# A change to a kernel

A Trainium2 kernel in raw Bass. Each change is traced through the code before it is run; then its result is given, and at the end why.

## The inputs

From the reference program:

~~~python
kernel_name = 'mk_metaformer_d2_conv_nchw96_r2_c54151'
~~~

The reference program's inputs, by name, type and shape:

~~~text
x: float32 [16, 48, 64, 64]
L0_conv_dw_w: float32 [4, 48, 1, 3, 3]
L0_conv_dw_b: float32 [4, 48]
L0_conv_pw_w: float32 [4, 48, 48, 1, 1]
L0_conv_pw_b: float32 [4, 48]
L0_conv_router_w: float32 [4, 48]
L0_conv_router_b: float32 [4]
L0_ffn_W1: float32 [192, 48]
L0_ffn_b1: float32 [192]
L0_ffn_W2: float32 [48, 192]
L0_ffn_b2: float32 [48]
L1_conv_ln_w: float32 [48]
L1_conv_ln_b: float32 [48]
L1_conv_in_w: float32 [4, 192, 48]
L1_conv_conv_w: float32 [4, 96, 4]
L1_conv_conv_b: float32 [4, 96]
L1_conv_xp_w: float32 [4, 38, 96]
L1_conv_dt_w: float32 [4, 96, 6]
L1_conv_dt_b: float32 [4, 96]
L1_conv_A_log: float32 [4, 96, 16]
L1_conv_Dp: float32 [4, 96]
L1_conv_out_w: float32 [4, 48, 96]
L1_ffn_W1: float32 [192, 48]
L1_ffn_b1: float32 [192]
L1_ffn_W2: float32 [48, 192]
L1_ffn_b2: float32 [48]
~~~

## The kernel

This version passes the check below. Parts that the changes do not touch are left out, as marked.

~~~python
from contextlib import ExitStack
import numpy as np
import concourse.bass as bass
from concourse import mybir
F32 = mybir.dt.float32
F16 = mybir.dt.float16
BF16 = mybir.dt.bfloat16
F8 = mybir.dt.float8e5
ALU = mybir.AluOpType
ACT = mybir.ActivationFunctionType
AXX = mybir.AxisListType.X
B, C, H, W = 16, 48, 64, 64
R = 2 * C
PX = H * W
PAIRS = B // 2
CH = 512
NCH = PX // CH
ROWS = CH // W
E = 4
TAPS = 9
HP = H + 2
HID = 4 * C
GRP = 32
GB = 4
NG = GRP // GB
ST = GRP * 2
QH = H // 2
L = QH * QH
DI = 2 * C
NS = 16
KC = 4
PADL = KC - 1
DG = 128 // NS
G = DI // DG
BLK = 32
NB = DI // BLK
GPB = BLK // DG
QUADS = 4
UNITS = 2 * QUADS
DT_SLOT = 4
OUT_SLOT = 8
LAG = 3
ACT_TAPS, DVE_TAPS, PE_TAPS = (0, 1, 2), (3, 4, 5), (6, 7, 8)
LN_DEPTH = 4
WA = 4 * R
ARENA = 31760
WS = KC + 3
SM = TAPS + 2
def program(nc, a):
    ctx = ExitStack()
    def sb(name, shape, dt=F32):
        return ctx.enter_context(nc.sbuf_tensor(name, shape, dt))
    def sem(name):
        return ctx.enter_context(nc.semaphore(name))
    with ctx:
# ... lines 56 to 84 left out
        small = sb("small", [DI, 2, WS])
# ... lines 86 to 104 left out
        arena = sb("arena", [128, ARENA])
        top = [0]
        def cut(rows, n, dt=F32, at=None):
            if at is None:
                at = top[0]
                top[0] += n
            v = arena[0:rows, at:at + n]
            return v if dt == F32 else v.bitcast(dt)
# ... lines 113 to 141 left out
        xip = cut(DI, PADL + L + 1)
# ... lines 143 to 148 left out
        du = two_of(cut(DI, 2 * L))
        at_parts = top[0]
        parts = [cut(DI, L, BF16) for _ in range(3)]
        cv = cut(DI, L, at=at_parts + 2 * L)
# ... lines 153 to 160 left out
        ps = ctx.enter_context(nc.psum_tensor("ps", [128, 8, 512], F32))
        def two(b, rows=128):
            return ps[0:rows, b:b + 2, :].rearrange("p b n -> p (b n)")
        const_in = sem("const_in")
# ... lines 165 to 182 left out
        expert_ready = sem("expert_ready")
        conv_ready = sem("conv_ready")
        gelu_ready = sem("gelu_ready")
        pw_ready = sem("pw_ready")
        mixed = sem("mixed")
        fc1_ready = sem("fc1_ready")
        hf_ready = sem("hf_ready")
        hr_ready = sem("hr_ready")
        h8_ready = sem("h8_ready")
        fc2_ready = sem("fc2_ready")
        yf_ready = sem("yf_ready")
        ffn_done = sem("ffn_done")
        centre_ready = sem("centre_ready")
        half_products = sem("half_products")
        pix_ps = sem("pix_ps")
        pix_act = sem("pix_act")
        pix_dve = sem("pix_dve")
        ln_act = sem("ln_act")
        ln_dve = sem("ln_dve")
        cen_ps = sem("cen_ps")
        wa_in = sem("wa_in")
        wo_in = sem("wo_in")
        w_cur = sem("w_cur")
        pads = sem("pads")
        inproj = sem("inproj")
        xip_ready = sem("xip_ready")
        sz_ready = sem("sz_ready")
        conv1 = sem("conv1")
        xi_ready = sem("xi_ready")
        dt_ready = sem("dt_ready")
        bc_evac = sem("bc_evac")
        bc_out = sem("bc_out")
        b_in = sem("b_in")
        c_in = sem("c_in")
        soft_act = sem("soft_act")
        soft_dve = sem("soft_dve")
        split_act = sem("split_act")
        split_dve = sem("split_dve")
        split_pool = sem("split_pool")
        sp_in = [sem("sp_in0"), sem("sp_in1")]
        taps_step = sem("taps_step")
        prods_ready = sem("prods_ready")
        first_taps = sem("first_taps")
        conv_done = sem("conv_done")
        mo_copied = sem("mo_copied")
        mo_added = sem("mo_added")
        skip_ready = sem("skip_ready")
        dbc_ready = sem("dbc_ready")
        ubc_ready = sem("ubc_ready")
        da_ready = sem("da_ready")
        bu_ready = sem("bu_ready")
        h_ready = sem("h_ready")
        pr_ready = sem("pr_ready")
        y_acc = sem("y_acc")
        yd_ready = sem("yd_ready")
# ... lines 238 to 249 left out
        CONST_IN = 16 * len(loads)
        ONE = 1
        T_IN, C_COL, T_ROW, C_ROW, T_NORM, T_OUT, C_INVH, T_BACK, C_INVW = range(9)
        NCR = GRP * R // 512
        SIZE = {s: NG for s in range(9)}
        SIZE[C_ROW] = NCR
        BY_ACT = [T_IN, C_COL, T_ROW, C_ROW, T_NORM, C_INVH, T_BACK]
        PS_PAIR = sum(SIZE.values())
        ACT_PAIR = sum(SIZE[s] for s in BY_ACT)
        def ps_before(s):
            return sum(SIZE[t] for t in range(s))
        def act_before(s):
            return sum(SIZE[t] for t in BY_ACT if t < s)
        IN_ORDER = (NG // 2,) + tuple(c for c in range(NG) if c != NG // 2)
        centre_ps = ps[:, NG // 2, GB * R:(GB + 1) * R]
        (D_SUMS, D_MASKED, _, D_CENTRED2, _, D_VAR2, D_NORMED2, _) = range(1, 9)
        A_SQUARE = 1
        (A_LOG_V, A_LOG_S, A_RSTD, A_ROOT, A_SQUARE2, _, A_LOG2, A_RSTD2) = range(NG + 1, NG + 9)
        LN_DVE, LN_ACT = 8, NG + 8
        CHAIN = 39
        SPL = 16 * 3 * NB
        def flat(t):
            return t.rearrange("p g r -> p (g r)")
        def image(t):
            return t.rearrange("p (h w) -> p h w", w=W)
        def tap_source(t, k):
            dy, dx = divmod(k, 3)
            return padded[:, t * ROWS + dy:t * ROWS + dy + ROWS, dx:dx + W]
        def scan_units(eng, piece, early, unit):
            early(0, 0)
            for slot in range(G):
                piece(slot, 0, 0)
            early(0, 1)
            unit(0, 0, None, (0, 1), (1, 0))
            with eng.Fori(0, QUADS - 2) as q:
                unit(q, 1, (q, 0), (q + 1, 0), (q + 1, 1))
                unit(q + 1, 0, (q, 1), (q + 1, 1), (q + 2, 0))
            q = QUADS - 2
            unit(q, 1, (q, 0), (q + 1, 0), (q + 1, 1))
            unit(q + 1, 0, (q, 1), (q + 1, 1), None)
            unit(q + 1, 1, (q + 1, 0), None, None)
        def settled(eng):
            eng.nop(nofuse=True)
        block = ctx.enter_context(nc.Block())
        @block.sync
        def _(sync):
            for counter in (ffn_done, mo_ready, mo_copied, mo_added):
                sync.sem_inc(counter, ONE)
            sync.sem_inc(conv1, KC * ONE)
            sync.sem_inc(out_stored, 16 * ONE)
            for dst, name in loads:
                sync.dma_start(dst, a[name]).then_inc(const_in, 16)
            sync.dma_start(xin[:], a["x"][0]).then_inc(x_in, 16)
            sync.dma_start(wa[:], a["wa"][0]).then_inc(wa_in, 16)
            def pair(p, last):
                with sync.Fori(0, QUADS) as q:
                    for i in range(2):
                        v = p * UNITS + q * 2 + i
                        sync.wait_ge(bc_evac, v + 1)
                        sync.dma_start(a["bc"][i], bc_rows).then_inc(bc_out, 16)
                        if i == 1:
                            sync.dma_start(wa[:], a["wa"][q + 1]).then_inc(wa_in, 16)
                        for k in range(3):
                            if k < 2:
                                sync.wait_ge(split_act, v * 4 + 2 * k + 2)
                            else:
                                sync.wait_ge(split_pool, v * 2 + 2)
                            for b in range(NB):
                                sync.dma_start(
                                    sp[k * BLK:(k + 1) * BLK, i, b].rearrange("p t n -> p (t n)"),
                                    parts[k][b * BLK:(b + 1) * BLK, :]).then_inc(sp_in[i], 16)
                            if k == 0:
                                sync.wait_ge(bc_out, (v + 1) * 16)
                                for mat, row, arrived in ((bmat, 0, b_in), (cmat, NS, c_in)):
                                    sync.dma_start(mat[:, i, :], a["bc"][i][row:row + NS, :]
                                                   .rearrange("(o s) n -> o s n", o=1)
                                                   .broadcast_to([DG, NS, L])).then_inc(arrived, 16)
                        if i == 1:
                            sync.wait_ge(mo_ready, v - 1 + ONE)
                            sync.dma_start(wo[:], a["wo"][q]).then_inc(wo_in, 16)
                if not last:
                    sync.wait_ge(pix_ps, p * PS_PAIR + ps_before(C_INVW))
                    sync.dma_start(xin[:], a["x"][p + 1]).then_inc(x_in, 16)
                for j in range(NCH):
                    sync.wait_ge(ffn_done, p * 2 * NCH + NCH + j + 1 + ONE)
                    sync.dma_start(a["out"][p][:, j * CH:(j + 1) * CH],
                                   x[:, j * CH:(j + 1) * CH]).then_inc(out_stored, 16)
            with sync.Fori(0, PAIRS - 1) as p:
                pair(p, False)
            pair(PAIRS - 1, True)
            sync.wait_ge(out_stored, 16 * NCH * PAIRS + 16 * ONE)
            sync.wait_ge(wa_in, 16 * (PAIRS * QUADS + 1))
        @block.tensor
        def _(pe):
# ... lines 344 to 347 left out
            pe.wait_ge(setup_dve, 1)
            def norm_mean(n, j, src, depth, first):
                if not (first and j < depth):
                    pe.wait_ge(normed, n - depth + 1)
                pe.matmul(ps[0:R, j % depth, :], centre[:], src[:, j * CH:(j + 1) * CH],
                          start=True, stop=True).then_inc(centred, 1)
            def norm_var(n, j, depth, first):
                pe.wait_ge(squared, n + 1)
                if not (first and j < depth):
                    pe.wait_ge(logged, n - depth + 1)
                pe.matmul(ps[0:R, depth + j % depth, :], average[:], sq[:, j % depth, :],
                          start=True, stop=True).then_inc(averaged, 1)
# ... lines 360 to 388 left out
            def turn(src, rows_in, rows_out, ready):
                for c in range(NG):
                    ready(c)
                    for g in range(GB):
                        mm = pe.transpose(ps[0:rows_out, c, g * rows_in:(g + 1) * rows_in],
                                          src(c * GB + g), ident[0:rows_in, 0:rows_in])
                    mm.then_inc(pix_ps, 1)
            def transform(src, mat, ready):
                for c in range(NG):
                    ready(c)
                    for g in range(GB):
                        mm = pe.matmul(ps[0:R, c, g * 128:(g + 1) * 128], src(c * GB + g), mat[:],
                                       start=True, stop=True)
                    mm.then_inc(pix_ps, 1)
            with pe.Fori(0, PAIRS) as p:
                pe.wait_ge(ffn_done, p * 2 * NCH + ONE)
                pe.wait_ge(x_in, (p + 1) * 16)
                n0 = p * 3 * NCH
# ... lines 407 to 434 left out
                for n, c in enumerate(IN_ORDER):
                    pe.wait_ge(ffn_done, p * 2 * NCH + c + 1 + ONE)
                    for g in range(GB):
                        px = (c * GB + g) * 128
# ... lines 439 to 445 left out
                def by_half(step):
                    def ready(c):
                        if c % (NG // 2) == 0:
                            pe.wait_ge(ln_dve, p * LN_DVE + step + c // (NG // 2))
                    return ready
                def all_by_act(stage):
                    def ready(c):
                        if c == 0:
                            pe.wait_ge(pix_act, p * ACT_PAIR + act_before(stage))
                    return ready
# ... lines 456 to 465 left out
                def input_product(q, i, k):
                    for c in range(2):
                        mm = pe.matmul(ps[0:DI, 6 + c, :], wa[:, (2 * k + i) * R:(2 * k + i + 1) * R],
                                       xq[:, bass.ds(q * L + c * 512, 512)], start=True, stop=True)
                    mm.then_inc(inproj, 1)
                def early(q, i):
                    if i == 0:
                        pe.wait_ge(wa_in, (p * QUADS + q + 1) * 16)
                    input_product(q, i, 0)
                def piece(slot, q, i):
                    v = p * UNITS + q * 2 + i
                    if slot == 0:
                        pe.wait_ge(xip_ready, v + 1)
                        input_product(q, i, 1)
                    if slot == DT_SLOT:
                        pe.wait_ge(w_cur, (v + 1) * 3)
                        pe.wait_ge(sz_ready, v + 1)
                        pe.wait_ge(xi_ready, v + 1)
                        for c in range(2):
                            mm = pe.matmul(ps[:, 6 + c, :], wdt[:, i, :], xi[:, i, c * 512:(c + 1) * 512],
                                           start=True, stop=True)
                        mm.then_inc(dt_ready, 1)
                def states(v, m):
                    pe.wait_ge(pr_ready, v * G + m + 1)
                    for c in range(2):
                        mm = pe.matmul(ps[0:DI, c, :], gather[:, m, :], pr[:, m % LAG, c * 512:(c + 1) * 512],
                                       start=(m == 0), stop=(m == G - 1))
                    mm.then_inc(y_acc, 1)
                def project(v, q, i):
                    pe.wait_ge(wo_in, (p * QUADS + q + 1) * 16)
                    pe.wait_ge(yz_ready, v + 1)
                    for c in range(2):
                        mm = pe.matmul(ps[0:R, 6 + c, :], wo[:, i, :], yz[:, c * 512:(c + 1) * 512],
                                       start=True, stop=True)
                    mm.then_inc(mo_ready, 1)
                def unit(q, i, before, after, then):
# ... lines 502 to 504 left out
                    for m in range(G):
# ... lines 506 to 530 left out
                        if m == OUT_SLOT and before:
                            if after:
                                pe.wait_ge(bc_evac, v + 2)
                            else:
                                pe.wait_ge(mo_added, p * QUADS + q + ONE)
                            project(v - 1, *before)
                        if m == G - 1 and then:
                            if not before:
                                pe.wait_ge(bc_evac, v + 2)
                            elif i == 1:
                                pe.wait_ge(mo_copied, p * QUADS + q + 1 + ONE)
                            else:
                                pe.wait_ge(mo_added, p * QUADS + q + ONE)
                            early(*then)
                def early_or_first(q, i):
                    if i == 1:
                        pe.wait_ge(bc_evac, p * UNITS + 1)
                    early(q, i)
                scan_units(pe, piece, early_or_first, unit)
                v = (p + 1) * UNITS - 1
                for m in range(G - LAG, G):
                    states(v, m)
                pe.wait_ge(mo_copied, (p + 1) * QUADS + ONE)
                project(v, QUADS - 1, 1)
                pe.wait_ge(mo_added, (p + 1) * QUADS + ONE)
                turn(lambda g: col[:, g * 128:(g + 1) * 128], R, 128, lambda c: None)
                transform(lambda g: xd[:, g, :], dct_i,
# ... lines 558 to 564 left out
        def _(act):
# ... lines 566 to 569 left out
            act.wait_ge(setup_dve, 1)
            def square(n, j, depth, first):
                act.wait_ge(centred, n + 1)
                if not (first and j < depth):
                    act.wait_ge(averaged, n - depth + 1)
                act.activation(sq[:, j % depth, :], ps[0:R, j % depth, :], ACT.Square).then_inc(squared, 1)
            def inv_std(n, j, e, depth, first):
                act.wait_ge(averaged, n + 1)
                if not (first and j < depth):
                    act.wait_ge(rstd_ready, n - depth + 1)
                act.activation(lnv[:, j % depth, :], ps[0:R, depth + j % depth, :], ACT.Ln,
                               bias=eps[0:R, e:e + 1]).then_inc(logged, 1)
                act.wait_ge(logged, n + 1)
                if not (first and j < depth):
                    act.wait_ge(normed, n - depth + 1)
                act.activation(rstd[:, j % depth, :], lnv[:, j % depth, :], ACT.Exp,
                               scale=-0.5).then_inc(rstd_ready, 1)
            def ffn(p, layer):
                n0 = p * 3 * NCH + (1 + layer) * NCH
                f0 = p * 2 * NCH + layer * NCH
                for t in range(NCH + 2):
# ... lines 591 to 594 left out
                    if 0 <= t - 2 < NCH:
# ... lines 596 to 599 left out
                        act.activation(hf[:, j % 2, :], ps[:, 4:7, :].rearrange("p b n -> p (b n)"),
                                       ACT.Copy).then_inc(hf_ready, 1)
            def evac(p, stage, dst, rows, cols):
                for c in range(SIZE[stage]):
                    act.wait_ge(pix_ps, p * PS_PAIR + ps_before(stage) + c + 1)
                    act.activation(dst[:, c * cols:(c + 1) * cols], ps[0:rows, c, 0:cols],
                                   ACT.Copy).then_inc(pix_act, 1)
            def evac_turned(p, stage, dst):
                turned = dst[:].rearrange("p (v u) -> p u v", u=W)
                for c in range(NG):
                    act.wait_ge(pix_ps, p * PS_PAIR + ps_before(stage) + c + 1)
                    act.activation(turned[:, 2 * GB * c:2 * GB * (c + 1), :],
                                   ps[0:R, c, :].rearrange("p (u v) -> p u v", v=W),
                                   ACT.Copy).then_inc(pix_act, 1)
            with act.Fori(0, PAIRS) as p:
                act.wait_ge(ffn_done, p * 2 * NCH + ONE)
                settled(act)
                exp_table()
# ... lines 618 to 623 left out
                act.wait_ge(logit_max, p + 1)
                act.activation(rt[:, 1, :], rt[:, 0, :], ACT.Exp, bias=rs[:, 0:1]).then_inc(exps_ready, 1)
                act.preload_act_table(ACT.Gelu)
                act.wait_ge(expert_ready, p + 1)
                for t in range(NCH + 3):
                    if t < NCH:
                        if t >= 4:
                            act.wait_ge(first_taps, (p * NCH + t - 3) * 2)
                        for k in ACT_TAPS:
                            act.activation(image(prods[:, t % 4, k, :]), tap_source(t, k), ACT.Copy,
                                           scale=sel_small[:, k:k + 1]).then_inc(prods_ready, 1)
                    if t >= 3:
                        j = t - 3
# ... lines 637 to 639 left out
                        act.activation(gel[:, j % 2, :], taps[:, j % 4, :], ACT.Gelu,
                                       bias=sel_small[:, TAPS:TAPS + 1]).then_inc(gelu_ready, 1)
                exp_table()
                ffn(p, 0)
                chunk = lambda t, c: flat(t)[:, c * GB * R:(c + 1) * GB * R]
                for n, c in enumerate(IN_ORDER):
                    act.wait_ge(pix_ps, p * PS_PAIR + ps_before(T_IN) + n + 1)
                    act.activation(chunk(pix, c), ps[:, c, 0:GB * R], ACT.Copy).then_inc(pix_act, 1)
                    act.activation(chunk(pix2, c), ps[:, c, 0:GB * R], ACT.Square).then_inc(ln_act, 1)
                l0 = p * LN_ACT
                d0 = p * LN_DVE
                halves = lambda t: [flat(t)[:, h * GRP * R // 2:(h + 1) * GRP * R // 2] for h in range(2)]
                act.wait_ge(ln_dve, d0 + D_SUMS)
                act.activation(nrm[:, 1, :], nrm[:, 0, :], ACT.Ln, bias=eps[:, 0:1],
                               scale=1.0 / C).then_inc(ln_act, 1)
                act.activation(nrm[:, 3, :], nrm[:, 0, :], ACT.Ln).then_inc(ln_act, 1)
                act.wait_ge(ln_act, l0 + A_LOG_V)
                act.activation(nrm[:, 2, :], nrm[:, 1, :], ACT.Exp, scale=-0.5).then_inc(ln_act, 1)
                act.wait_ge(ln_act, l0 + A_LOG_S)
                act.activation(nrm[:, 4, :], nrm[:, 3, :], ACT.Exp, scale=0.5).then_inc(ln_act, 1)
                evac_turned(p, C_COL, col)
                evac(p, T_ROW, flat(pix2), 128, GB * R)
                evac(p, C_ROW, flat(xd[:]), 128, 512)
                for h in range(2):
                    act.wait_ge(ln_dve, d0 + D_CENTRED2 + h)
                    act.activation(halves(pix2)[h], halves(pix)[h], ACT.Square).then_inc(ln_act, 1)
                act.wait_ge(ln_dve, d0 + D_VAR2)
                act.activation(st[:, 2, :], st[:, 1, :], ACT.Ln, bias=eps[:, 1:2],
                               scale=1.0 / C).then_inc(ln_act, 1)
                act.wait_ge(ln_act, l0 + A_LOG2)
                act.activation(st[:, 3, :], st[:, 2, :], ACT.Exp, scale=-0.5).then_inc(ln_act, 1)
                xq4 = xq[:].rearrange("p (a b h w) -> p b w a h", a=2, b=2, h=QH)
                for c in range(NG):
                    act.wait_ge(pix_ps, p * PS_PAIR + ps_before(T_NORM) + c + 1)
                    w0 = 2 * GB * c
                    act.activation(xq4[:, w0 // QH, w0 % QH:w0 % QH + 2 * GB],
                                   ps[0:R, c, :].rearrange("p (w a h) -> p w a h", a=2, h=QH),
                                   ACT.Identity, bias=ln_wb[:, 1:2], scale=ln_wb[:, 0:1]).then_inc(pix_act, 1)
                def early(q, i):
                    v = p * UNITS + q * 2 + i
                    act.wait_ge(inproj, v * 2 + 1)
                    act.wait_ge(conv1, v * KC + KC * ONE)
                    act.activation(xip[:, PADL:PADL + L], two(6, DI), ACT.Copy).then_inc(xip_ready, 1)
                def piece(slot, q, i, first=True):
                    v = p * UNITS + q * 2 + i
                    if slot == DT_SLOT - 1:
                        act.preload_act_table(ACT.Silu)
                        act.wait_ge(conv1, (v + 1) * KC + KC * ONE)
                        if not first:
                            act.wait_ge(yd_ready, v - 1)
                        act.activation(xi[:, i, :], cv, ACT.Silu,
                                       bias=small[:, i, KC:KC + 1]).then_inc(xi_ready, 1)
                        act.wait_ge(inproj, v * 2 + 2)
                        if not first:
                            act.wait_ge(yz_ready, v - 1)
                        act.activation(sz[:, i, :], two(6, DI), ACT.Silu).then_inc(sz_ready, 1)
                        exp_table()
                    if slot == DT_SLOT:
                        act.wait_ge(dt_ready, v + 1)
                        act.activation(sp_abs, two(6, DI), ACT.Abs,
                                       bias=small[:, i, KC + 1:KC + 2]).then_inc(soft_act, 1)
                    if slot == DT_SLOT + 1:
                        act.wait_ge(soft_act, v * 3 + 1)
                        act.activation(sp_log, sp_abs, ACT.Exp, scale=-1.0).then_inc(soft_act, 1)
                        act.wait_ge(soft_act, v * 3 + 2)
                        act.activation(sp_abs, sp_log, ACT.Ln, bias=eps[0:DI, 2:3]).then_inc(soft_act, 1)
                        act.wait_ge(soft_dve, v * 3 + 1)
                        act.activation(bc_rows, two(6)[DI:128, :], ACT.Copy).then_inc(bc_evac, 1)
                    part = lambda k, t: parts[k][:, t * L:(t + 1) * L]
                    if slot == DT_SLOT + 2:
                        act.wait_ge(soft_dve, v * 3 + 2)
                        act.activation(part(0, 0), du[:, 0, :], ACT.Copy).then_inc(split_act, 1)
                    if slot == DT_SLOT + 3:
                        act.wait_ge(soft_dve, v * 3 + 3)
                        act.activation(part(0, 1), du[:, 1, :], ACT.Copy).then_inc(split_act, 1)
                    if slot in (DT_SLOT + 3, DT_SLOT + 4):
                        t = slot - DT_SLOT - 3
                        act.wait_ge(split_dve, v * 2 + t + 1)
                        act.activation(part(1, t), du[:, t, :], ACT.Copy).then_inc(split_act, 1)
                def unit(q, i, before, after, then):
                    v = p * UNITS + q * 2 + i
                    for m in range(G):
                        act.wait_ge(dbc_ready, v * G + m + 1)
                        if before or m >= 2:
                            act.wait_ge(h_ready, v * G + m - 1)
                        act.activation(da[:, m % 2, :], two(2), ACT.Exp,
                                       scale=a_cur[:, i, m:m + 1]).then_inc(da_ready, 1)
                        if after:
                            piece(m, *after, not before)
                        if m == OUT_SLOT + 1 and i == 1:
                            act.wait_ge(mo_ready, v + ONE)
                            colq = col[:].rearrange("p (b w a h) -> p a b h w", a=2, b=2, w=QH)
                            act.activation(colq[:, q // 2, q % 2], two(6, R).rearrange("p (h w) -> p h w", w=QH),
                                           ACT.Copy).then_inc(mo_copied, 1)
                        if m == G - 1 and then:
                            early(*then)
                scan_units(act, piece, early, unit)
                evac_turned(p, C_INVH, xq)
                evac(p, T_BACK, flat(pix), 128, GB * R)
                ffn(p, 1)
        @block.vector
        def _(dve):
            dve.wait_ge(const_in, CONST_IN)
            for f, r in ((w1f, w1[:]), (w2f, w2[:]), (b1f, b1q[:]), (b2f, b2q[:])):
                last = dve.tensor_copy(r, f, saturate=False)
            last.then_inc(dve_chain, 1)
            dve.wait_ge(dve_chain, 1)
            dve.tensor_copy(spread[:], spread_in)
            dve.tensor_copy(b1[:], b1q[:])
            dve.tensor_copy(b2[:], b2q[:])
            dve.wait_ge(setup_act, 1)
            dve.tensor_scalar(a_all[:], a_exp, -1.0, None, ALU.mult)
            dve.wait_ge(setup_pe, 1)
            dve.tensor_copy(wdt_all[:, :, 0:DI], ps[0:DI, 0:QUADS, 0:DI]).then_inc(setup_dve, 1)
            dve.wait_ge(setup_dve, 1)
            def ffn(p, layer):
                n0 = p * 3 * NCH + (1 + layer) * NCH
                f0 = p * 2 * NCH + layer * NCH
                for t in range(1, NCH + 4):
                    if 0 <= t - 4:
                        j = t - 4
                        dve.wait_ge(fc2_ready, f0 + j + 1)
                        if j >= 2:
                            dve.wait_ge(yb_ready, f0 + j - 1)
# ... lines 764 to 772 left out
                    if 0 <= t - 2 < NCH:
# ... lines 774 to 777 left out
                        dve.tensor_scalar(hr[:, j % 2, 0:2 * CH], hf[:, j % 2, 0:2 * CH],
                                          b1[:, layer, 0:1], 0.0, ALU.add, ALU.max).then_inc(hr_ready, 1)
                        dve.tensor_scalar(hr[:, j % 2, 2 * CH:], hf[:, j % 2, 2 * CH:],
                                          b1[:, layer, 1:2], 0.0, ALU.add, ALU.max).then_inc(hr_ready, 1)
                    if 0 <= t - 4:
                        j = t - 4
                        dve.wait_ge(yf_ready, f0 + j + 1)
                        if j >= 2:
                            dve.wait_ge(ffn_done, f0 + j - 1 + ONE)
                        dve.tensor_scalar(yb[:, j % 2, :], yf[:, j % 2, :], b2[:, layer:layer + 1], None,
                                          ALU.add).then_inc(yb_ready, 1)
                    if 0 <= t - 2 < NCH:
                        j = t - 2
# ... lines 791 to 795 left out
            with dve.Fori(0, PAIRS) as p:
                steps = [0]
                def link(ins):
                    steps[0] += 1
                    ins.then_inc(dve_chain, 1)
                    dve.wait_ge(dve_chain, p * CHAIN + 1 + steps[0])
                dve.wait_ge(borders, (p + 1) * 2)
# ... lines 803 to 818 left out
                link(dve.reduce_max(rs[:, 1:2], rt[:, 0, :], AXX))
                dve.tensor_scalar(rs[:, 0:1], rs[:, 1:2], -1.0, None, ALU.mult).then_inc(logit_max, 1)
                dve.wait_ge(exps_ready, p + 1)
                link(dve.reduce_sum(rs[:, 2:3], rt[:, 1, :], AXX))
# ... lines 823 to 843 left out
                dve.wait_ge(expert_ready, p + 1)
                dve.wait_ge(out_stored, p * 16 * NCH + 16 * ONE)
                for t in range(NCH + 2):
                    if t < NCH:
                        acc = taps[:, t % 4, :]
                        dve.wait_ge(first_taps, (p * NCH + t + 1) * 2)
                        for n, k in enumerate(DVE_TAPS):
                            if n:
                                dve.wait_ge(taps_step, (p * NCH + t) * len(DVE_TAPS) + n)
                            dve.scalar_tensor_tensor(out=image(acc), in0=tap_source(t, k),
                                                     scalar=sel_small[:, k:k + 1], in1=image(acc),
                                                     op0=ALU.mult, op1=ALU.add).then_inc(taps_step, 1)
                        dve.wait_ge(taps_step, (p * NCH + t + 1) * len(DVE_TAPS))
                        dve.wait_ge(conv_ready, p * NCH + t + 1)
                        dve.tensor_tensor(acc, acc, ps[0:R, t % 4, :], ALU.add).then_inc(conv_done, 1)
                    if t >= 2:
                        j = t - 2
                        dve.wait_ge(pw_ready, p * NCH + j + 1)
                        dve.scalar_tensor_tensor(out=x[:, j * CH:(j + 1) * CH], in0=ps[0:R, 4 + j % 4, :],
                                                 scalar=pw_bias[:, 0:1], in1=xin[:, j * CH:(j + 1) * CH],
                                                 op0=ALU.add, op1=ALU.add).then_inc(mixed, 1)
                ffn(p, 0)
                a0 = p * LN_ACT
# ... lines 867 to 872 left out
                def subtract_mean(src, h):
                    link(dve.reduce_sum(half_st(0, h), rows(half(src, h)), AXX))
                    link(dve.tensor_scalar(half_st(1, h), half_st(0, h), 1.0 / C, None, ALU.mult))
                    dve.tensor_tensor(rows(half(pix, h)), rows(half(src, h)), spread_c(half_st(1, h)),
                                      ALU.subtract).then_inc(ln_dve, 1)
                def scale(k, h):
                    dve.tensor_tensor(rows(half(pix, h)), rows(half(pix, h)), spread_c(half_st(k, h)),
                                      ALU.mult).then_inc(ln_dve, 1)
# ... lines 881 to 900 left out
                link(dve.tensor_tensor(by_image(st[:, 5, :]), by_image(nrm[:, 5, 0:ST]),
                                       of_centre(nrm[:, 5, ST:ST + 2]), ALU.mult))
                link(dve.tensor_scalar(st[:, 6, :], st[:, 5, :], 1e-6, None, ALU.add))
                link(dve.reciprocal(st[:, 5, :], st[:, 6, :]))
                link(dve.tensor_tensor(st[:, 0, :], st[:, 4, :], nrm[:, 2, 0:ST], ALU.mult))
                link(dve.tensor_tensor(by_image(st[:, 1, :]), by_image(st[:, 0, :]),
                                       of_centre(nrm[:, 2, ST:ST + 2]), ALU.mult))
                link(dve.tensor_tensor(st[:, 6, :], st[:, 1, :], st[:, 5, :], ALU.mult))
                link(dve.scalar_tensor_tensor(out=st[:, 7, :], in0=st[:, 6, :], scalar=0.7,
                                              in1=nrm[:, 2, 0:ST], op0=ALU.is_ge, op1=ALU.mult))
                for h in range(2):
                    scale(7, h)
                for h in range(2):
                    dve.wait_ge(pix_act, p * ACT_PAIR + act_before(C_ROW) + (h + 1) * NCR // 2)
                    subtract_mean(xd, h)
                for h in range(2):
                    dve.wait_ge(ln_act, a0 + A_SQUARE2 + h)
                    ins = dve.reduce_sum(half_st(1, h), rows(half(pix2, h)), AXX)
                ins.then_inc(ln_dve, 1)
                dve.wait_ge(ln_act, a0 + A_RSTD2)
                for h in range(2):
                    scale(3, h)
                assert steps[0] == CHAIN, steps
                dve.wait_ge(pads, p + 1)
                colq = col[:].rearrange("p (b w a h) -> p a b h w", a=2, b=2, w=QH)
                def early(q, i):
                    dve.tensor_copy(small[:, i, :], small_all[:, q, :]).then_inc(w_cur, 1)
                    dve.tensor_copy(wdt[:, i, :], wdt_all[:, q, :]).then_inc(w_cur, 1)
                def piece(slot, q, i, first=True):
                    v = p * UNITS + q * 2 + i
                    if slot == 0:
                        dve.tensor_copy(a_cur[:, i, :], a_all[:, q, :]).then_inc(w_cur, 1)
                    for k in {0: (0, 1), 1: (2,), 2: (3,)}.get(slot, ()):
                        if k == 0:
                            dve.wait_ge(w_cur, v * 3 + 2)
                            dve.wait_ge(xip_ready, v + 1)
                            if not first:
                                dve.wait_ge(xi_ready, v)
                            ins = dve.tensor_scalar(cv, xip[:, 0:L], small[:, i, 0:1], None, ALU.mult)
                        else:
                            dve.wait_ge(conv1, v * KC + k + KC * ONE)
                            ins = dve.scalar_tensor_tensor(
                                out=cv, in0=xip[:, k:k + L], scalar=small[:, i, k:k + 1], in1=cv,
                                op0=ALU.mult, op1=ALU.add)
                        ins.then_inc(conv1, 1)
                    if slot == DT_SLOT:
                        dve.wait_ge(dt_ready, v + 1)
                        dve.wait_ge(soft_act, v * 3 + 1)
                        if not first:
                            dve.wait_ge(split_pool, v * 2)
                        dve.tensor_scalar(du[:, 0, :], two(6, DI), small[:, i, KC + 1:KC + 2], 0.0,
                                          ALU.add, ALU.max).then_inc(soft_dve, 1)
                    if slot == DT_SLOT + 1:
                        dve.wait_ge(soft_dve, v * 3 + 1)
                        dve.wait_ge(soft_act, v * 3 + 3)
                        dve.tensor_tensor(du[:, 0, :], du[:, 0, :], sp_abs, ALU.add).then_inc(soft_dve, 1)
                    if slot == DT_SLOT + 2:
                        dve.wait_ge(soft_dve, v * 3 + 2)
                        dve.tensor_tensor(du[:, 1, :], du[:, 0, :], xi[:, i, :], ALU.mult).then_inc(soft_dve, 1)
                    if slot in (DT_SLOT + 2, DT_SLOT + 3):
                        t = slot - DT_SLOT - 2
                        dve.wait_ge(soft_dve, v * 3 + 3)
                        dve.wait_ge(split_act, v * 4 + t + 1)
                        dve.tensor_tensor(du[:, t, :], du[:, t, :], parts[0][:, t * L:(t + 1) * L],
                                          ALU.subtract).then_inc(split_dve, 1)
                def add_skip(v, i):
                    dve.wait_ge(y_acc, (v + 1) * G)
                    dve.wait_ge(skip_ready, v + 1)
                    dve.scalar_tensor_tensor(out=yz, in0=xi[:, i, :], scalar=skip_w[:, 0:1],
                                             in1=two(0, DI), op0=ALU.mult, op1=ALU.add).then_inc(yd_ready, 1)
                def gate(v, i):
                    dve.wait_ge(yd_ready, v + 1)
                    dve.tensor_tensor(yz, yz, sz[:, i, :], ALU.mult).then_inc(yz_ready, 1)
                def add_output(v, q):
                    dve.wait_ge(mo_ready, v + 1 + ONE)
                    dve.wait_ge(mo_copied, p * QUADS + q + 1 + ONE)
                    dst = colq[:, q // 2, q % 2]
                    dve.tensor_tensor(dst, dst, two(6, R).rearrange("p (h w) -> p h w", w=QH),
                                      ALU.add).then_inc(mo_added, 1)
                def unit(q, i, before, after, then):
                    v = p * UNITS + q * 2 + i
                    for m in range(G):
                        if m == LAG + 1:
                            if before:
                                dve.wait_ge(yd_ready, v)
                            dve.tensor_copy(skip_w[:], small_all[:, q, KC + 2:KC + 3]).then_inc(skip_ready, 1)
                        if m == LAG - 1 and before:
                            add_skip(v - 1, 1 - i)
                        if m == LAG and before:
# ... lines 990 to 993 left out
                        if m == 0:
                            dve.wait_ge(b_in, (v + 1) * 16)
                        dve.tensor_tensor(bu[:, m % 2, :], two(4), bmat[:, i, :], ALU.mult).then_inc(bu_ready, 1)
                        dve.wait_ge(da_ready, v * G + m + 1)
                        dve.wait_ge(bu_ready, v * G + m + 1)
                        if before or m >= 2:
                            dve.wait_ge(pr_ready, v * G + m - 1)
                        dve.tensor_tensor_scan(hs[:, m % 2, :], da[:, m % 2, :], bu[:, m % 2, :], 0.0,
                                               ALU.mult, ALU.add).then_inc(h_ready, 1)
                        if after:
                            piece(m, *after, not before)
# ... lines 1005 to 1013 left out
                for c in range(NG):
                    dve.wait_ge(pix_ps, p * PS_PAIR + ps_before(T_OUT) + c + 1)
                    part = flat(xd[:])[:, c * GB * R:(c + 1) * GB * R]
                    dve.tensor_tensor(part, part, ps[:, c, 0:GB * R], ALU.add).then_inc(pix_dve, 1)
                for c in range(NG):
                    dve.wait_ge(pix_ps, p * PS_PAIR + ps_before(C_INVW) + c + 1)
                    part = x[:, c * 512:(c + 1) * 512]
                    dve.tensor_tensor(part, part, ps[0:R, c, :], ALU.add).then_inc(pix_dve, 1)
                ffn(p, 1)
        @block.gpsimd
        def _(pool):
            pool.wait_ge(setup_dve, 1)
            def ffn(p, layer):
                f0 = p * 2 * NCH + layer * NCH
                for j in range(NCH):
                    pool.wait_ge(yb_ready, f0 + j + 1)
                    xj = x[:, j * CH:(j + 1) * CH]
                    pool.tensor_tensor(xj, xj, yb[:, j % 2, :], ALU.add).then_inc(ffn_done, 1)
            with pool.Fori(0, PAIRS) as p:
                pool.wait_ge(ffn_done, p * 2 * NCH + ONE)
                settled(pool)
                pool.memset(padded[:, 0:HP:HP - 1, :], 0.0).then_inc(borders, 1)
                pool.memset(padded[:, 1:1 + H, 0:HP:HP - 1], 0.0).then_inc(borders, 1)
                for t in range(NCH):
                    acc = taps[:, t % 4, :]
                    pool.wait_ge(prods_ready, (p * NCH + t) * 3 + 2)
                    if t >= 4:
                        pool.wait_ge(gelu_ready, p * NCH + t - 3)
                    pool.tensor_tensor(acc, prods[:, t % 4, 0, :], prods[:, t % 4, 1, :],
                                       ALU.add).then_inc(first_taps, 1)
                    pool.wait_ge(prods_ready, (p * NCH + t) * 3 + 3)
                    pool.wait_ge(first_taps, (p * NCH + t) * 2 + 1)
                    pool.tensor_tensor(acc, acc, prods[:, t % 4, 2, :], ALU.add).then_inc(first_taps, 1)
                ffn(p, 0)
                pool.wait_ge(centre_ready, p + 1)
                for n, c in enumerate(IN_ORDER):
                    if c >= NG // 2:
                        groups = slice(c * GB, (c + 1) * GB)
                        pool.wait_ge(pix_act, p * ACT_PAIR + act_before(T_IN) + n + 1)
                        pool.tensor_tensor(xd[:, groups, :], pix[:, groups, :],
                                           cb[:].rearrange("p (o r) -> p o r", o=1)
                                           .broadcast_to([128, GB, R]), ALU.mult).then_inc(half_products, 1)
                pool.memset(xip[:, 0:PADL], 0.0).then_inc(pads, 1)
                def piece(slot, q, i):
                    v = p * UNITS + q * 2 + i
                    if slot in (DT_SLOT + 3, DT_SLOT + 4):
                        t = slot - DT_SLOT - 3
                        pool.wait_ge(split_act, v * 4 + 3 + t)
                        half = slice(t * L, (t + 1) * L)
                        pool.tensor_tensor(parts[2][:, half], du[:, t, :], parts[1][:, half],
                                           ALU.subtract).then_inc(split_pool, 1)
                def unit(q, i, before, after, then):
                    v = p * UNITS + q * 2 + i
                    pool.wait_ge(c_in, (v + 1) * 16)
                    for m in range(G):
                        if after:
                            piece(m, *after)
                        pool.wait_ge(h_ready, v * G + m + 1)
                        if before or m >= LAG:
                            pool.wait_ge(y_acc, v * G + m - LAG + 1)
                        pool.tensor_tensor(pr[:, m % LAG, :], hs[:, m % 2, :], cmat[:, i, :],
                                           ALU.mult).then_inc(pr_ready, 1)
                scan_units(pool, piece, lambda q, i: None, unit)
                ffn(p, 1)
def dct_matrix(n):
    k = np.arange(n)
    m = np.cos(np.pi * (2 * k[None, :] + 1) * k[:, None] / (2 * n)) * np.sqrt(2.0 / n)
    m[0] *= 1.0 / np.sqrt(2.0)
    return m.astype(np.float32)
def constants():
# ... lines 1084 to 1097 left out
    return {
# ... lines 1099 to 1106 left out
        "rank": np.tile(np.arange(E, 0, -1, dtype=np.float32), (R, 1)),
        "eps": np.tile(np.array([1e-6, 1e-5, 1.0], np.float32), (128, 1)),
    }
def layouts(v):
    f = {k: np.asarray(t) for k, t in v.items()}
    def twice(t):
        return np.concatenate([t, t], axis=0)
    def diagonal(t):
        o = np.zeros((2, t.shape[0], 2, t.shape[1]), np.float32)
        o[0, :, 0] = t
        o[1, :, 1] = t
        return o.reshape(2 * t.shape[0], 2 * t.shape[1])
# ... lines 1119 to 1125 left out
    o["router_b"] = np.tile(f["L0_conv_router_b"], (R, 1))
# ... lines 1127 to 1163 left out
def kernel(**inputs):
    import concourse.bacc as bacc
    from concourse.bass_utils import run_bass_kernel_spmd
    arrays = {k: np.ascontiguousarray(t) for k, t in {**constants(), **layouts(inputs)}.items()}
    nc = bacc.Bacc("TRN2", target_bir_lowering=False, num_devices=1)
    args = {k: nc.dram_tensor(f"in_{k}", t.shape, mybir.dt.from_np(t.dtype), kind="ExternalInput").ap()
            for k, t in arrays.items()}
    args["bc"] = nc.dram_tensor("bc", (2, 2 * NS, PX // QUADS), F32, kind="Internal").ap()
    args["out"] = nc.dram_tensor("out", (PAIRS, R, PX), F32, kind="ExternalOutput").ap()
    program(nc, args)
    r = run_bass_kernel_spmd(nc, [{f"in_{k}": t for k, t in arrays.items()}], core_ids=[0])
    return np.asarray(r.results[0]["out"]).reshape(B, C, H, W)
~~~

## The check

Each version is built for the chip and then run in the instruction-level simulator with its race detector on. The run must end, and the outputs must be finite and agree with the reference within bounds. A version can fail by a data race, a semaphore race, a deadlock, NaN or inf, wrong values, a read of memory that it has not written, or a refusal by the build. The simulator fills memory that was never written with NaN and refuses most reads of bytes that still belong to an earlier tile.

## Change 1, to the kernel above

~~~diff
--- before.py
+++ after.py
@@ -207,6 +207,7 @@
         inproj = sem("inproj")
         xip_ready = sem("xip_ready")
         sz_ready = sem("sz_ready")
+        tap0_ready = sem("tap0_ready")
         conv1 = sem("conv1")
         xi_ready = sem("xi_ready")
         dt_ready = sem("dt_ready")
@@ -295,7 +296,7 @@
         def _(sync):
             for counter in (ffn_done, mo_ready, mo_copied, mo_added):
                 sync.sem_inc(counter, ONE)
-            sync.sem_inc(conv1, KC * ONE)
+            sync.sem_inc(conv1, (KC - 1) * ONE)
             sync.sem_inc(out_stored, 16 * ONE)
             for dst, name in loads:
                 sync.dma_start(dst, a[name]).then_inc(const_in, 16)
@@ -678,13 +679,18 @@
                 def early(q, i):
                     v = p * UNITS + q * 2 + i
                     act.wait_ge(inproj, v * 2 + 1)
-                    act.wait_ge(conv1, v * KC + KC * ONE)
+                    act.wait_ge(conv1, (v + ONE) * (KC - 1))
                     act.activation(xip[:, PADL:PADL + L], two(6, DI), ACT.Copy).then_inc(xip_ready, 1)
                 def piece(slot, q, i, first=True):
                     v = p * UNITS + q * 2 + i
+                    if slot == 0:
+                        act.wait_ge(xip_ready, v + 1)
+                        if not first:
+                            act.wait_ge(xi_ready, v)
+                        act.activation(cv, xip[:, 0:L], ACT.Copy, scale=small[:, i, 0:1]).then_inc(tap0_ready, 1)
                     if slot == DT_SLOT - 1:
                         act.preload_act_table(ACT.Silu)
-                        act.wait_ge(conv1, (v + 1) * KC + KC * ONE)
+                        act.wait_ge(conv1, (v + 1 + ONE) * (KC - 1))
                         if not first:
                             act.wait_ge(yd_ready, v - 1)
                         act.activation(xi[:, i, :], cv, ACT.Silu,
@@ -698,19 +704,22 @@
                         act.wait_ge(dt_ready, v + 1)
                         act.activation(sp_abs, two(6, DI), ACT.Abs,
                                        bias=small[:, i, KC + 1:KC + 2]).then_inc(soft_act, 1)
+                        if not first:
+                            act.wait_ge(split_pool, v * 2)
+                        act.activation(du[:, 0, :], two(6, DI), ACT.Relu,
+                                       bias=small[:, i, KC + 1:KC + 2]).then_inc(soft_act, 1)
                     if slot == DT_SLOT + 1:
-                        act.wait_ge(soft_act, v * 3 + 1)
+                        act.wait_ge(soft_act, v * 4 + 1)
                         act.activation(sp_log, sp_abs, ACT.Exp, scale=-1.0).then_inc(soft_act, 1)
-                        act.wait_ge(soft_act, v * 3 + 2)
+                        act.wait_ge(soft_act, v * 4 + 3)
                         act.activation(sp_abs, sp_log, ACT.Ln, bias=eps[0:DI, 2:3]).then_inc(soft_act, 1)
-                        act.wait_ge(soft_dve, v * 3 + 1)
                         act.activation(bc_rows, two(6)[DI:128, :], ACT.Copy).then_inc(bc_evac, 1)
                     part = lambda k, t: parts[k][:, t * L:(t + 1) * L]
                     if slot == DT_SLOT + 2:
-                        act.wait_ge(soft_dve, v * 3 + 2)
+                        act.wait_ge(soft_dve, v * 2 + 1)
                         act.activation(part(0, 0), du[:, 0, :], ACT.Copy).then_inc(split_act, 1)
                     if slot == DT_SLOT + 3:
-                        act.wait_ge(soft_dve, v * 3 + 3)
+                        act.wait_ge(soft_dve, v * 2 + 2)
                         act.activation(part(0, 1), du[:, 1, :], ACT.Copy).then_inc(split_act, 1)
                     if slot in (DT_SLOT + 3, DT_SLOT + 4):
                         t = slot - DT_SLOT - 3
@@ -930,36 +939,23 @@
                     v = p * UNITS + q * 2 + i
                     if slot == 0:
                         dve.tensor_copy(a_cur[:, i, :], a_all[:, q, :]).then_inc(w_cur, 1)
-                    for k in {0: (0, 1), 1: (2,), 2: (3,)}.get(slot, ()):
-                        if k == 0:
-                            dve.wait_ge(w_cur, v * 3 + 2)
-                            dve.wait_ge(xip_ready, v + 1)
-                            if not first:
-                                dve.wait_ge(xi_ready, v)
-                            ins = dve.tensor_scalar(cv, xip[:, 0:L], small[:, i, 0:1], None, ALU.mult)
+                    if slot in range(KC - 1):
+                        k = slot + 1
+                        if k == 1:
+                            dve.wait_ge(tap0_ready, v + 1)
                         else:
-                            dve.wait_ge(conv1, v * KC + k + KC * ONE)
-                            ins = dve.scalar_tensor_tensor(
-                                out=cv, in0=xip[:, k:k + L], scalar=small[:, i, k:k + 1], in1=cv,
-                                op0=ALU.mult, op1=ALU.add)
-                        ins.then_inc(conv1, 1)
-                    if slot == DT_SLOT:
-                        dve.wait_ge(dt_ready, v + 1)
-                        dve.wait_ge(soft_act, v * 3 + 1)
-                        if not first:
-                            dve.wait_ge(split_pool, v * 2)
-                        dve.tensor_scalar(du[:, 0, :], two(6, DI), small[:, i, KC + 1:KC + 2], 0.0,
-                                          ALU.add, ALU.max).then_inc(soft_dve, 1)
+                            dve.wait_ge(conv1, (v + ONE) * (KC - 1) + k - 1)
+                        dve.scalar_tensor_tensor(out=cv, in0=xip[:, k:k + L], scalar=small[:, i, k:k + 1],
+                                                 in1=cv, op0=ALU.mult, op1=ALU.add).then_inc(conv1, 1)
                     if slot == DT_SLOT + 1:
-                        dve.wait_ge(soft_dve, v * 3 + 1)
-                        dve.wait_ge(soft_act, v * 3 + 3)
+                        dve.wait_ge(soft_act, v * 4 + 4)
                         dve.tensor_tensor(du[:, 0, :], du[:, 0, :], sp_abs, ALU.add).then_inc(soft_dve, 1)
                     if slot == DT_SLOT + 2:
-                        dve.wait_ge(soft_dve, v * 3 + 2)
+                        dve.wait_ge(soft_dve, v * 2 + 1)
                         dve.tensor_tensor(du[:, 1, :], du[:, 0, :], xi[:, i, :], ALU.mult).then_inc(soft_dve, 1)
                     if slot in (DT_SLOT + 2, DT_SLOT + 3):
                         t = slot - DT_SLOT - 2
-                        dve.wait_ge(soft_dve, v * 3 + 3)
+                        dve.wait_ge(soft_dve, v * 2 + 2)
                         dve.wait_ge(split_act, v * 4 + t + 1)
                         dve.tensor_tensor(du[:, t, :], du[:, t, :], parts[0][:, t * L:(t + 1) * L],
                                           ALU.subtract).then_inc(split_dve, 1)
~~~

### Trace

1. The hunks, in order.
 - New semaphore `tap0_ready`.
 - `conv1` is preset to 3 instead of 4.
 - ACT `early`: the `conv1` wait becomes `(v + ONE) * (KC - 1)`.
 - ACT `piece` slot 0: a new Copy writes `cv` from `xip[:, 0:L]`, with scale `small[:, i, 0:1]`.
 - ACT slot 3: the `conv1` wait is rescaled.
 - ACT slot 4: a new Relu writes `du[:, 0, :]` from PSUM banks 6 and 7, bias `small[:, i, 5:6]`, behind `split_pool`.
 - ACT slots 5 to 7: `soft_act` waits move to 4 per v, `soft_dve` waits to 2 per v, and the `soft_dve` wait before the `bc_rows` copy goes.
 - DVE `piece`: tap 0 is removed with its waits on `w_cur`, `xip_ready` and `xi_ready`. Taps 1 to 3 move to slots 0 to 2. The slot 4 max goes with its waits on `dt_ready`, `soft_act` and `split_pool`. Later waits are rescaled.

2. `conv1` counts. The preset is 3. ACT `early` at v=0 waits for 3, so it passes. DVE adds three per v. Tap k=2 at v=0 waits 3+1=4, k=3 waits 5, and the ACT Silu waits (0+1+1)*3=6. At v=1, `early` waits 6 and the Silu waits 9. At v=63, the last of 64 units, the Silu waits 65*3=195, which is 3+192. The counts close.

3. `soft_act` counts. Per v the increments are Abs 1, Relu 2, Exp 3, Ln 4. Exp waits 4v+1 for `sp_abs`, Ln waits 4v+3 for `sp_log`, and DVE waits 4v+4, which covers both Relu and Ln. `soft_dve` has two increments left: the add (2v+1) and the product (2v+2). ACT `part(0,0)` waits 2v+1, `part(0,1)` waits 2v+2, and the DVE subtract waits 2v+2. Closed by those lines.

4. Does DVE lose the order on `xi` that `dt_ready` carried? `du[:, 1, :] = du0 * xi` waits `soft_dve` 2v+1, whose producer waited for `soft_act` 4v+4. ACT issued Abs only after `dt_ready` v+1, and PE had waited `xi_ready` v+1 before that matmul. The chain reaches the Silu.

5. Can PE overwrite banks 6 and 7 under the Relu? PE reuses them behind `bc_evac`. The `bc_rows` copy follows the Ln, which waited for `soft_act` 4v+3, a value that requires the Relu's increment. The deleted `soft_dve` wait guarded a DVE reader of the banks that no longer exists. Closed.

6. Is `du[:, 0, :]` free when the Relu writes it? The last readers are ACT `part(1,0)`, the DVE subtract, and the pool subtract. `split_pool` v*2 means both pool halves of v-1 are done; pool waited `split_act` for the ACT parts, which waited `split_dve`. For v=1 `first` is true because `before` is None, so this wait is skipped. There ACT is in the unit v=0, behind `dbc_ready` 1; the PE lines that wait for the split DMAs are left out, so this is not judged further.

7. Is `cv` free? `cv` sits at `at_parts + 2 * L`, the words of `parts[2]`, which sync copies to `sp`. In a unit ACT reaches `piece(0, ...)` after `dbc_ready` v*G+1. The PE side, presumably waiting `sp_in`, is left out, so nothing is concluded. The Silu that read the earlier `cv` is on ACT's own queue, and `xi_ready` v is waited when `first` is false.

8. Is the new Copy legal? It has an SBUF source and destination with a per-partition scale, the form already used in `scale=sel_small[:, k:k + 1]`. The `xip` read is behind `act.wait_ge(xip_ready, v + 1)`, so ACT's own write is complete. The zero pads are another matter: pool writes `xip[:, 0:PADL]` and only DVE is shown waiting `pads`. ACT's tap 0 reads columns 0 to 2. Pool does the memset after `half_products`; PE may wait for those products in omitted lines, but the memset comes after them with its own `pads` increment. No printed ACT wait names `pads`. It is a second candidate.

9. Who orders `small`? DVE `early(q, i)` does `dve.tensor_copy(small[:, i, :], small_all[:, q, :]).then_inc(w_cur, 1)`. The removed line `dve.wait_ge(w_cur, v * 3 + 2)` was the wait before tap 0. Later ACT reads of `small` inherited it through `conv1`. The new Copy reads `small[:, i, 0:1]` on ACT. At p=0, v=0 its waits are `xip_ready` 1, raised by ACT itself. Behind that are `inproj` 1 and `conv1` 3, the preset.

10. Does `inproj` 1 imply the copy? PE's `early(0, 0)` waits `wa_in`. Its input `xq` comes from ACT's T_NORM evacuation, which needs DVE's last `scale(3, h)` through `ln_dve`. DVE performs `scale(3, 1)`, then `dve.wait_ge(pads, p + 1)`, then the `small` copy. So the chain reaches DVE only up to the instruction before the wait. The copy comes after it and feeds nothing that ACT has waited for. The only printed wait on `w_cur` is PE's, at slot 4: `pe.wait_ge(w_cur, (v + 1) * 3)`, far after slot 0.

11. Might the tap chain restore it? DVE tap 1 waits `tap0_ready` v+1, which comes from ACT after the read. That orders the read before tap 1, not the copy before the read. DVE's own taps now also read `small[:, i, k:k+1]` with no `w_cur` wait after the copy; the Trainium skill's VectorE page says the drain does not make a same-engine read-after-write safe. `a_cur` stands between the two, so a stale value there is less plain.

12. Later trips. At v=1, ACT's `early(0, 1)` needs `inproj` 3, gated on PE by `bc_evac` 1, and `conv1` 6. DVE's copy into `small[:, 1, :]` follows its slot pieces, so none of these reaches it. In the steady units ACT's slot 0 follows `h_ready` v*G-1, the scan at m=14 of the previous unit; the DVE lines holding that `early` are left out. The first trip is enough.

13. Which failure shows? DVE's copy is short, while PE transposes and evacuations run before ACT's read, so the timing probably gives right values and the stale or NaN read may not occur. The accesses are nevertheless unordered on every schedule: a write by DVE and a read by ACT of `small[:, 0, 0:1]`, and likewise pool's `xip` pads against ACT's read. No count deadlocks by steps 2 and 3. The forecast is a data race, the `small` pair first, the pads second.

Verdict before the run: it fails with a data race (chance of passing: 6 in 100).

### Result

The version failed with a data race.

~~~text
RaceCondition: Single-core race (core 0)
READ(arena) without proper synchronization with prior op WRITE(arena) which is Pool instruction #36, but this READ is only synchronized with Pool instructions through #35.
Prior Instruction I-5817 :  PL Memset out=[dt.float32@arena_set:[[31760, 96], [1, 3]]] mode=Const constant=0  update:S[pads]++1
Current Instruction I-2769 : ACT Activation wait:S[xip_ready]>=R[Activation_tmp_2375] out=[dt.float32@arena_set+20484:[[31760, 96], [1, 1024]]] in=[dt.float32@arena_set:[[31760, 96], [1, 1024]], 0, dt.float32@small_set:[[14, 96], [1, 1]], 0] func=ActivationFunctionType.Copy  update:S[tap0_ready]++1
~~~

## Trying a fix

Step 8 found this fault: Pool instruction #36 is the `pads` memset of `xip[:, 0:PADL]`, and I-2769 is ACT's tap 0, waiting only on `xip_ready` and raising `tap0_ready`. Step 9 found the same slip on `small`, whose `w_cur` wait disappeared; both waits move to ACT.

~~~diff
--- before.py
+++ after.py
@@ -685,4 +685,5 @@
                     v = p * UNITS + q * 2 + i
                     if slot == 0:
+                        act.wait_ge(w_cur, v * 3 + 2)
                         act.wait_ge(xip_ready, v + 1)
                         if not first:
@@ -743,4 +744,5 @@
                         if m == G - 1 and then:
                             early(*then)
+                act.wait_ge(pads, p + 1)
                 scan_units(act, piece, early, unit)
                 evac_turned(p, C_INVH, xq)
~~~

The `pads` wait orders Pool's memset before every tap 0 of the pair, and `w_cur` at 3v+2 covers both copies of DVE's `early`. Through `tap0_ready` DVE's taps are ordered after the `small` copy too. The uncounted `a_cur` increment follows the counted ones on DVE. Neither producer appears to need ACT's tap 0 first, so no deadlock is expected. The main risk is a second race on `cv` or `du`, whose aliases and PE waits are partly left out. Chance of passing: 85 in 100.

The patched version passed the check.

The run confirms that the two waits together pass; neither was tested alone, and the version was not run on a chip. They cure the order and keep the change. "both waits move to ACT" is false for `pads`: DVE keeps `dve.wait_ge(pads, p + 1)`. Placed before `scan_units`, ACT's wait also holds `early`, which writes other columns; slot 0 would do. A count of `v * 3 + 1` would cover the `small` copy.

## Why change 1 failed

A read must be ordered after an earlier write of the same bytes by another engine, as the reported race shows. Before the change tap 0 ran on DVE, behind the one `pads` wait that DVE's program places ahead of its pieces. ACT's own copy writes only from column `PADL` on, so its completion count says nothing of the columns before.

A chip is exposed too: the Trainium skill's overview says engines synchronize only through semaphores and that unsynchronized access to the same memory is a real hazard. Whether the pads would actually be read too early there is not run.

The trace in hindsight. Step 8 found the reported pair: "No printed ACT wait names `pads`". Step 13 is false in rank: "the `small` pair first, the pads second"; the run reported the pads. Step 12 is false: "the scan at m=14 of the previous unit"; G is 96 // 8 = 12, so `h_ready` at v*G-1 reaches m=10. Step 1 is false where it says "Taps 1 to 3 move to slots 0 to 2": the removed table `{0: (0, 1), 1: (2,), 2: (3,)}` already ran taps 1 to 3 in those slots, so only tap 0 moved.

The second fault, `small` read on ACT with no `w_cur` wait (steps 9 and 10), stands in the printed lines, but no run shows it alone. The patched version lacks it, and DVE's taps, the concern of step 11, inherit the order through `tap0_ready`.

Steps 6, 7 and 12 rested partly on left-out lines; the patched version's pass shows no race there for steps 6 and 7, and none for step 12 with the `w_cur` wait added. The likely right values in step 13 were a guess.

To carry over. When an instruction moves to another engine, list every semaphore its old engine had waited for, including waits placed once before the loop such as `pads`, and check that on the new engine the instruction is ordered, by a wait or an explicit drain of its own or through a chain of waits, after each writer of every operand, pads and per-partition scales included, and after the earlier readers and writers of its output.
